# A change to a kernel

A Trainium2 kernel in raw Bass. Each change is traced through the code before it is run; then its result is given, and at the end why.

## The inputs

From the reference program:

~~~python
kernel_name = 'mk_prb_d2_jaxref_r4_c7d531'
~~~

The reference program's inputs, by name, type and shape:

~~~text
L0_attn_hidden_states: float32 [4, 1024, 256]
L0_attn_alpha: float32 [1, 1, 256]
L0_attn_fc_w: float32 [256, 256]
L0_attn_fc_b: float32 [256]
L0_attn_fc_r_w: float32 [256, 256]
L0_attn_fc_r_b: float32 [256]
L0_attn_fc_i_w: float32 [256, 256]
L0_attn_fc_i_b: float32 [256]
L0_attn_fc_gate_w: float32 [256, 256]
L0_attn_fc_gate_b: float32 [256]
L0_attn_norm_w: float32 [256]
L0_attn_norm2_w: float32 [256]
L0_attn_mlp_gate_w: float32 [768, 256]
L0_attn_mlp_gate_b: float32 [768]
L0_attn_mlp_fc_w: float32 [768, 256]
L0_attn_mlp_fc_b: float32 [768]
L0_attn_out_w: float32 [256, 768]
L0_attn_out_b: float32 [256]
L0_ffn_fast_b: float32 [16, 16]
L0_ffn_w_fc: float32 [1024, 256]
L0_ffn_w_proj: float32 [256, 1024]
L0_ffn_u: float32 [1024, 16]
L0_ffn_v: float32 [16, 256]
L0_ffn_gate: float32 []
L1_attn_norm_w: float32 [256]
L1_attn_skip_w: float32 [512, 256]
L1_attn_in_w: float32 [512, 256]
L1_attn_conv_w: float32 [512, 4]
L1_attn_conv_b: float32 [512]
L1_attn_wd1: float32 [64, 512]
L1_attn_wd2: float32 [512, 64]
L1_attn_wd2_b: float32 [512]
L1_attn_wB: float32 [16, 512]
L1_attn_wC: float32 [16, 512]
L1_attn_A_log: float32 [512, 16]
L1_attn_W_D: float32 [512]
L1_attn_out_w: float32 [256, 512]
L1_ffn_gate_w: float32 [256, 8]
L1_ffn_gate_b: float32 [8]
L1_ffn_w1: float32 [8, 256, 2048]
L1_ffn_b1: float32 [8, 2048]
L1_ffn_w2: float32 [8, 1024, 256]
L1_ffn_b2: float32 [8, 256]
~~~

## The kernel

This version passes the check below. Parts that the changes do not touch are left out, as marked.

~~~python
import math
from contextlib import ExitStack
import concourse.bass as bass
from concourse import mybir
P = 128
F32 = mybir.dt.float32
F32R = mybir.dt.float32r
BF16 = mybir.dt.bfloat16
I32 = mybir.dt.int32
U32 = mybir.dt.uint32
ALU = mybir.AluOpType
ACT = mybir.ActivationFunctionType
AX_X = mybir.AxisListType.X
NTOK = 4096
SEQ = 1024
D = 256
KD = D // P
T = 512
NCH = NTOK // T
CPS = SEQ // T
SUB = T // P
MLP = 768
KM = MLP // P
HID = 1024
KH = HID // P
# ... lines 26 to 29 left out
BANKS = 8
# ... lines 31 to 42 left out
NE = 8
TOPK = 2
FF = 1024
KF = FF // P
NJ = NTOK // P
NPICK = TOPK * NJ
S = 256
# ... lines 50 to 53 left out
EXT = 4
REC = D + EXT
FMS = 4
def layer0(nc, dram):
    for name, shape in (("rec", (NSLOT, REC)), ("ext", (P, NJ, EXT))):
        dram[name] = nc.dram_tensor("scratch_" + name, shape, F32, kind="Internal").ap()
# ... lines 60 to 66 left out
    with ExitStack() as ctx:
        def sb(name, shape, dt=F32):
            return ctx.enter_context(nc.sbuf_tensor(name, shape, dt))
        def sem(name):
            return ctx.enter_context(nc.semaphore(name))
        bank = [ctx.enter_context(nc.psum_tensor(f"bank{i}", [P, T], F32)) for i in range(BANKS)]
# ... lines 73 to 78 left out
        brow = sb("brow", [P, D])
# ... lines 80 to 92 left out
        sp = sb("sp", [P, 3, KD])
# ... lines 94 to 100 left out
        xn1 = sb("xn1", [P, SUB, D])
# ... lines 102 to 135 left out
        drained = [sem(f"drained{i}") for i in range(BANKS)]
# ... lines 137 to 151 left out
        s_ln = sem("s_ln")
# ... lines 153 to 168 left out
        def wait_filled(eng, g, c):
            b, i = place[g]
            eng.wait_ge(filled[b], c * uses + (uses + i + 1))
        def wait_drained(eng, g, c):
            b, i = place[g]
            eng.wait_ge(drained[b], c * uses + (uses + i + 1))
# ... lines 175 to 291 left out
            def decay(c):
                for k in range(KD):
                    wait_drained(act, f"R{k}", c)
                    if k == 0:
                        act.wait_ge(s_scan, (c + 1) * KD + KD)
                    act.activation(aT[:, k], rT[:, k], ACT.Exp, scale=ca[:, k:k + 1]).then_inc(s_a, 1)
# ... lines 298 to 346 left out
            def step(ins, then_wait=True):
                ins.then_inc(s_prep, 1)
                n[0] += 1
                if then_wait:
                    dve.wait_ge(s_prep, n[0])
# ... lines 352 to 495 left out
        def _(pe):
# ... lines 497 to 503 left out
            for a in range(2):
                for k in range(KD):
                    last = mm(bank[1 + a][:], inv_d[:], wabs[:, k, a], start=(k == 0), stop=(k == KD - 1))
            last.then_inc(p_prep, 1)
            wabs = abs_j.rearrange("p k (a n) -> p (k a) n", a=2)
            for k in range(KH):
                last = mm(bank[3][:, 0:D], inv_h[:], wabs[:, k], start=(k == 0), stop=(k == KH - 1))
            last.then_inc(p_prep, 1)
            pe.wait_ge(s_prep, LOWZ_STEP)
            for k in range(KD):
                for a in range(2):
                    last = mm(bank[4 + 2 * k + a][:], low_z[:, k * P:(k + 1) * P], low_u[:, a * T:(a + 1) * T],
# ... lines 516 to 519 left out
            first = order.index("XT0")
# ... lines 521 to 525 left out
            def product(g, w, cols, rhs, nk, c, ready=None):
# ... lines 527 to 532 left out
                for k in range(nk):
                    if ready is not None:
                        ready(1, k)
                    last = mm(ps(g)[:], w[0][:, k, cols], rhs[1][:, k], start=False, stop=(k == nk - 1))
                inc_filled(last, g)
            def turn(g, src, k, c):
                wait_bank(pe, g, c)
                for s in range(SUB):
                    last = pe.transpose(ps(g)[:, s * P:(s + 1) * P], src[:, s, k * P:(k + 1) * P], ident[:])
# ... lines 542 to 563 left out
            with pe.Fori(0, NCH) as c:
# ... lines 565 to 571 left out
                for m in range(KH):
                    if m == FMS:
                        wait_bank(pe, "MS", c)
                        for k in range(KD):
                            pe.wait_ge(s_sq, c * KD + (k + 1))
                            last = mm(ps("MS")[:], inv_d[:], sq[:, k], start=(k == 0), stop=(k == KD - 1))
# ... lines 578 to 585 left out
                for j in range(2):
                    wait_bank(pe, f"O{j}", c)
                    for s in (2 * j, 2 * j + 1):
                        cols = slice(s * P, (s + 1) * P)
# ... lines 590 to 597 left out
                        for m in range(KM):
                            if s == 0:
                                wait_drained(pe, f"MF{m}", c)
                            last = mm(out, mT[:, m, cols], w_o[:, m], start=False, stop=(s % 2 == 1 and m == KM - 1),
# ... lines 602 to 610 left out
                for s in range(SUB):
                    for k in range(KD):
                        if s == 0:
                            wait_drained(pe, f"N{k}", c)
                        last = mm(ps("L")[:, s * 8:(s + 1) * 8], xn1T[:, k, s * P:(s + 1) * P], gw[:, k],
# ... lines 616 to 619 left out
E_IN = 512
KE = E_IN // P
NST = 16
DR = 64
TAPS = 4
PAD = TAPS - 1
# ... lines 626 to 628 left out
for _name, _n in (("norm_w", KD), ("conv_w", KE * TAPS), ("conv_b", KE), ("dt_b", KE), ("A_log", KE * NST),
                  ("W_D", KE)):
    V1[_name] = _at
    _at += _n
NV1 = _at
def mamba(nc, dram):
    HALF = KE // 2
    NB = 5
    NA = 4
    NG = 4
    NU = 2 * NST
# ... lines 640 to 646 stand in the diff
        p = q - 1 if g[0] == "O" else q + 2 if g[:2] == "IN" else q + 1
# ... lines 648 to 653 stand in the diff
    with ExitStack() as ctx:
        def sb(name, shape, dt=F32):
            return ctx.enter_context(nc.sbuf_tensor("m_" + name, shape, dt))
        def sem(name):
            return ctx.enter_context(nc.semaphore("m_" + name))
        y = ctx.enter_context(nc.psum_tensor("m_y", [P, HALF, T], F32))
        da = [ctx.enter_context(nc.psum_tensor(f"m_da{i}", [P, T], F32)) for i in range(NA)]
        cb = ctx.enter_context(nc.psum_tensor("m_cb", [P, T], F32))
        rb = ctx.enter_context(nc.psum_tensor("m_rb", [P, T], F32))
        dram["held"] = ExitStack()
        first = dram["held"].enter_context(nc.sbuf_tensor("m_first", [P, KE * (PAD + 2 * T) + 2 * KD * E_IN], F32))
        w_first = dram["held"].enter_context(nc.semaphore("m_w_first"))
        dram["first"], dram["w_first"] = first, w_first
        xpad = first[:, 0:KE * (PAD + 2 * T)].rearrange("p (e t) -> p e t", e=KE)
        w_si = first[:, KE * (PAD + 2 * T):].rearrange("p (k n) -> p k n", k=KD)
# ... lines 669 to 671 left out
        w_dt = sb("w_dt", [DR, E_IN])
# ... lines 673 to 677 left out
        xr = sb("xr", [P, KD, T])
        xres = xr[:].rearrange("p k t -> p (k t)").rearrange("p (s d) -> p s d", d=D)
        spare = sb("spare", [P, 4, KE, T])
        cv, ez, w, lw = spare[:, 1], spare[:, 1], spare[:, 2], spare[:, 3]
        y1 = [[spare[:, 0, 0:HALF], spare[:, 0, HALF:KE]], [sb("y1", [P, HALF, T])[:]] * 2]
        bcr = spare[DR:DR + 2 * NST, 1, KE - 1]
        pk = spare[:, 2:4]
        xs = [sb(f"xs{h}", [P, KE, T]) for h in range(2)]
        sk = [sb(f"sk{h}", [P, KE, T]) for h in range(2)]
        dl = [sb(f"dl{h}", [P, KE, T]) for h in range(2)]
        ux = [sb(f"ux{h}", [P, KE, T]) for h in range(2)]
        drb = sb("drb", [DR + 2 * NST, T])
        dr = drb[0:DR]
        brow = drb[DR:DR + 2 * NST]
        bc3 = [sb(f"bc3{h}", [3 * 2 * NST, T], BF16) for h in range(2)]
        bc2 = spare[DR:DR + 2 * NST, 1, KE - 2].bitcast(BF16)[:, 0:T]
        diag = sb("diag", [P, KE, P])
        bb = sb("bb", [P, 2, NG, T])
        work = sb("work", [P, NB + 4, HALF, T])
        bx, hc = work[:, 0:NB], work[:, NB:NB + 4]
        rows = sb("rows", [P, 2, REC])
        hh = sb("hh", [P, 2, HALF, T])
        mo = sb("mo", [P, 2, D])
# ... lines 701 to 706 stand in the diff
            n = math.prod(shape[1:])
            at = used[0]
            used[0] += n
            assert used[0] <= plan.shape[1]
            flat = plan[0:shape[0], at:at + n]
            if dt is not F32:
                flat = flat.bitcast(dt)
            names = "abc"[:len(shape) - 1]
            return flat.rearrange(f"p ({' '.join(names)}) -> p {' '.join(names)}", **dict(zip(names, shape[1:])))
        lg, m8, i8 = part([P, NJ, NE]), part([P, NJ, 8]), part([P, NJ, 8], U32)
        pick, oh, wts, ex = part([P, TOPK, NJ]), part([P, NPICK, NE]), part([P, TOPK, NJ]), part([P, 3, NJ])
        upper, ones, io_e, io_m, io_t = part([P, P]), part([P, P]), part([P, NE]), part([P, TMAX]), part([1, NT])
        tot, incl, cmp = part([P, NE, NPICK]), part([P, NE, NPICK]), part([P, NE, TMAX])
        nt, tend, base, dstf = part([P, NE]), part([P, NE]), part([P, NE]), part([P, NPICK])
        before, cmpt, texf, tex = part([P, NPICK, NE]), part([1, NT, NE]), part([1, NT]), part([1, NT], I32)
        ext = part([P, NJ, EXT])
# ... lines 723 to 728 stand in the diff
        b_in = [sem(f"b_in{i}") for i in range(2)]
        rows_in, picks_out = [sem(f"rows_in{i}") for i in range(2)], [sem(f"picks_out{i}") for i in range(2)]
        s_id, s_sel, s_pad, s_prep, s_A = sem("s_id"), sem("s_sel"), sem("s_pad"), sem("s_prep"), sem("s_A")
        filled, drained = sem("filled"), sem("drained")
        s_xp, s_pk, s_sum, s_cv, s_silu = sem("s_xp"), sem("s_pk"), sem("s_sum"), sem("s_cv"), sem("s_silu")
        s_row, s_ez, s_ln, s_wm, s_c, s_lw, s_dl, s_ux = (sem("s_row"), sem("s_ez"), sem("s_ln"), sem("s_wm"), sem("s_c"),
# ... lines 735 to 737 left out
        s_y1, s_diag, s_hi, s_res, s_mid, s_low = (sem("s_y1"), sem("s_diag"), sem("s_hi"), sem("s_res"), sem("s_mid"),
                                                   sem("s_low"))
        block = ctx.enter_context(nc.Block())
        def wait_filled(eng, g, p):
            eng.wait_ge(filled, turn[g, p] + 1)
        def wait_drained(eng, g, p):
            eng.wait_ge(drained, turn[g, p] + 1)
        def conv_w(e, k):
            at = V1["conv_w"] + e * TAPS + k
            return vec[:, at:at + 1]
        def column(name, e):
            return vec[:, V1[name] + e:V1[name] + e + 1]
        def region(p, e):
            at = PAD + (p % 2) * T
            return xpad[:, e, at:at + T]
        w_loads = [(w_x[:, :, 0:DR], dram["w_x"][:, :, 2 * NST:2 * NST + DR]),
                   (w_x[:, :, DR:DR + 2 * NST], dram["w_x"][:, :, 0:2 * NST]), (w_dt[:], dram["w_dt"]),
                   (w_out[:], dram["w_out"])]
        @block.sync
        def _(sp):
            sp.dma_start(lg, dram["logits"]).then_inc(lg_in, 16)
            sp.dma_start(vec[:], dram["vec1"]).then_inc(vec_in, 16)
            sp.dma_start(w_si, dram["w_si"]).then_inc(w_si_in, 16)
# ... lines 761 to 771 stand in the diff
                wait_filled(sp, "SK3", p - 1)
                sp.dma_start(xr[:], dram["xrT"][p * P:(p + 1) * P]).then_inc(xr_in, 16)
            def load_res(p):
                if p + 2 < NCH:
                    wait_filled(sp, "SK3", p + 2)
                if p > 0:
                    wait_filled(sp, "O1", p - 1)
                sp.dma_start(xres, dram["x1p"][p * T:(p + 1) * T, :].rearrange("(s p) d -> p s d", p=P)).then_inc(res_in, 16)
            def store_b(p):
                sp.wait_ge(s_row, p + 1)
                sp.dma_start(bT[p], brow[0:NST]).then_inc(b_out, 16)
            def load_b(G):
                p, j = G // 8, G % 4
                if p >= NCH:
                    return
                if G % 8 == 0:
                    sp.wait_ge(b_out, 16 * (p + 1))
                if G >= 2:
                    sp.wait_ge(s_bx, (G - 1) * NG)
                src = bT[p:p + 1, j * NG:(j + 1) * NG, :].to_broadcast([P, NG, T])
                sp.dma_start(bb[:, G % 2], src).then_inc(b_in[G % 2], 16)
            def store_rows(p, j):
# ... lines 794 to 815 stand in the diff
                load_b(8 * q + 2)
                load_b(8 * q + 3)
                more_rows(32 * q + 0)
                if q > 0:
                    load_res(q - 1)
                load_b(8 * q + 4)
# ... lines 822 to 824 left out
                if q + 2 < NCH:
                    if q > 0:
                        wait_filled(sp, "O1", q - 1)
                    load_xr(q + 2)
# ... lines 829 to 848 left out
            at = T + NTOK - T
            sp.dma_start(dram["mo"][at:at + 2 * P, :].rearrange("(s p) d -> p s d", p=P), mo[:]).then_inc(mo_out, 16)
            wait_drained(sp, "O1", NCH - 1)
            at = T + NTOK - 2 * P
            sp.dma_start(dram["mo"][at:at + 2 * P, :].rearrange("(s p) d -> p s d", p=P), mo2).then_inc(mo_out, 16)
            sp.wait_ge(mo_out, 32 * NCH)
        @block.gpsimd
        def _(pool):
            identity(pool, ident, s_id)
            pool.memset(sel[:], 0.0).then_inc(s_sel, 1)
            for k in range(3):
                pool.wait_ge(s_sel, k + 1)
                pool.affine_select(out=sel[:], in_=sel[:], compare_op=ALU.not_equal, fill=1.0, base=-(2 * NST * k + NST),
                                   pattern=[[-1, NST]], channel_multiplier=1).then_inc(s_sel, 1)
            pool.memset(xpad[:, :, 0:PAD], 0.0).then_inc(s_pad, 1)
            pool.memset(ones, 1.0).then_inc(s_c0, 1)
            pool.wait_ge(s_c0, 1)
            pool.affine_select(out=upper, in_=ones, compare_op=ALU.is_gt, fill=0.0, base=0, pattern=[[1, P]],
                               channel_multiplier=-1).then_inc(s_c0, 1)
            pool.iota(io_e, pattern=[[1, NE]], base=0, channel_multiplier=0,
                      allow_small_or_imprecise_dtypes=True).then_inc(s_c0, 1)
# ... lines 870 to 875 stand in the diff
                taps = pk[:, e % 2]
                pool.wait_ge(s_pk, (p * KE + e + 1) * TAPS)
                pool.tensor_tensor(taps[:, 0:2], taps[:, 0:2], taps[:, 2:4], ALU.add).then_inc(s_sum, 1)
                pool.wait_ge(s_sum, p * KE + e + 1)
                pool.tensor_tensor(cv[:, e], taps[:, 0], taps[:, 1], ALU.add).then_inc(s_cv, 1)
            def alone(q, n):
# ... lines 882 to 888 stand in the diff
            def times_x(p, j):
                cols = slice(HALF * j, HALF * (j + 1))
                pool.wait_ge(s_dl, 2 * p + j + 1)
                pool.wait_ge(s_silu, 2 * p + 1)
                pool.tensor_tensor(ux[p % 2][:, cols], dl[p % 2][:, cols], xs[p % 2][:, cols], ALU.mult).then_inc(s_ux, 1)
            def extra(q, n):
                p = q + 1
                if n == 2 and q >= 1:
                    times_x(q, 1)
                if p >= NCH or p < 0:
                    return
                if n in (1, 4, 7, 10):
                    conv(p, n // 3)
                if n == 17:
                    pool.wait_ge(s_row, p + 1)
                    pool.wait_ge(s_hi, p + 1)
                    alone(q, n)
                    pool.tensor_tensor(bcr, brow, bc3[p % 2][DR:DR + 2 * NST], ALU.subtract).then_inc(s_res, 1)
                    pool.wait_ge(s_res, p + 1)
                if n == 21:
                    pool.wait_ge(s_mid, 2 * p + 2)
                    alone(q, n)
                    pool.tensor_tensor(bc3[p % 2][0:2 * NST], bcr, bc2, ALU.subtract).then_inc(s_low, 1)
                    pool.wait_ge(s_low, p + 1)
                if p == 0:
                    return
                if n in (24, 29):
                    j = (n - 24) // 5
                    cols = slice(HALF * j, HALF * (j + 1))
                    pool.wait_ge(s_wm, 4 * p + 2 * j + 2)
                    pool.tensor_tensor(w[:, cols], ez[:, cols], w[:, cols], ALU.subtract).then_inc(s_c, 1)
                if n in (26, 30):
                    j = (n - 26) // 4
                    cols = slice(HALF * j, HALF * (j + 1))
                    pool.wait_ge(s_c, 2 * p + j + 1)
                    pool.wait_ge(s_ln, p + 1)
                    pool.tensor_tensor(lw[:, cols], lw[:, cols], w[:, cols], ALU.add).then_inc(s_lw, 1)
                if n in (27, 31):
                    j = (n - 27) // 4
                    cols = slice(HALF * j, HALF * (j + 1))
                    pool.wait_ge(s_lw, 2 * p + j + 1)
                    pool.tensor_tensor(dl[p % 2][:, cols], lw[:, cols], dl[p % 2][:, cols], ALU.add).then_inc(s_dl, 1)
                if n == 28:
                    times_x(p, 0)
            def inputs(u):
                q, n = u // NU, u % NU
                if n % NST == 0:
                    pool.wait_ge(s_ux, 2 * q + n // NST + 1)
# ... lines 937 to 942 stand in the diff
                slot = bb[:, (u // NG) % 2, n % NG:n % NG + 1]
                pool.tensor_tensor(bx[:, u % NB], ux[q % 2][:, cols], slot.to_broadcast([P, HALF, T]), ALU.mult).then_inc(s_bx, 1)
            for n in range(NU):
                extra(-1, n)
# ... lines 947 to 969 stand in the diff
            act.activation(A[:], vec[:, V1["A_log"]:V1["A_log"] + KE * NST], ACT.Exp).then_inc(s_prep, 1)
            act.wait_ge(s_id, 2)
            for e in range(KE):
# ... lines 973 to 979 stand in the diff
                    act.wait_ge(s_dl, 2 * p)
                if p * KE + e >= 2:
                    act.wait_ge(s_cv, p * KE + e - 1)
                at = (p % 2) * T
                for k in (0, 1) if half == 0 else (2,):
                    act.activation(pk[:, e % 2, k], xpad[:, e, at + k:at + k + T], ACT.Copy, scale=conv_w(e, k)).then_inc(s_pk, 1)
                if half == 1:
                    act.activation(pk[:, e % 2, PAD], region(p, e), ACT.Identity, scale=conv_w(e, PAD),
                                   bias=column("conv_b", e)).then_inc(s_pk, 1)
            def take_skip(p, e):
# ... lines 990 to 996 stand in the diff
                act.activation(xs[p % 2][:], cv, ACT.Silu).then_inc(s_silu, 1)
                act.activation(sk[p % 2][:], sk[p % 2][:], ACT.Silu).then_inc(s_silu, 1)
            def take_rows(p):
                wait_filled(act, "BD", p)
                if p >= 1:
                    act.wait_ge(b_out, 16 * p)
                    act.wait_ge(s_low, p)
                if p >= 2:
                    act.wait_ge(s_cb, (p - 1) * NU)
                act.activation(brow, rb[DR:DR + 2 * NST], ACT.Copy).then_inc(s_row, 1)
                act.activation(bc3[p % 2][DR:DR + 2 * NST, :], rb[DR:DR + 2 * NST], ACT.Copy).then_inc(s_hi, 1)
                act.activation(dr, rb[0:DR], ACT.Copy).then_inc(drained, 1)
            def take_rest(p):
                act.wait_ge(s_res, p + 1)
                act.activation(bc2, bcr, ACT.Copy).then_inc(s_mid, 1)
                act.wait_ge(s_mid, 2 * p + 1)
                act.activation(bc3[p % 2][2 * NST:4 * NST, :], bc2, ACT.Copy).then_inc(s_mid, 1)
            def take_step(p, e):
                wait_filled(act, f"DT{e}", p)
                if e == HALF:
                    act.wait_ge(s_low, p + 1)
                if p >= 2:
                    act.wait_ge(s_exp, (p - 1) * NU * HALF)
# ... lines 1020 to 1026 left out
            def extra(q, n):
                p, p2 = q + 1, q + 2
                if 0 <= p2 < NCH:
                    if n in (26, 28, 30):
                        take_in(p2, (n - 26) // 2)
                if 0 <= p < NCH:
                    if n == 0:
                        take_in(p, 3)
                    if n < 12 and n % 3 < 2:
                        taps(p, n // 3, n % 3)
                    if n in (2, 4, 6, 8):
                        take_skip(p, (n - 2) // 2)
                if q > 0 and n in (10, 12):
                    take_out(q - 1, (n - 10) // 2)
                if 0 <= p < NCH:
                    if n == 12:
                        silu(p)
                    if n == 16:
                        take_rows(p)
                    if n == 18:
                        take_rest(p)
                    if n in (18, 20, 22, 24):
                        take_step(p, (n - 18) // 2)
                    if n in (21, 25):
                        half = (n - 21) // 4
                        wait_drained(act, f"DT{2 * half + 1}", p)
                        both = ez[:, HALF * half:HALF * (half + 1)]
                        act.activation(both, both, ACT.Exp, scale=-1.0).then_inc(s_ez, 1)
                    if n == 25:
                        act.wait_ge(s_ez, 2 * p + 2)
                        act.activation(lw, ez, ACT.Ln, bias=1.0).then_inc(s_ln, 1)
                    if n in (22, 26):
                        half = (n - 22) // 4
                        both = slice(HALF * half, HALF * (half + 1))
                        act.wait_ge(s_ez, 2 * p + half + 1)
                        act.activation(w[:, both], ez[:, both], ACT.Identity, bias=1.0).then_inc(s_wm, 1)
                    if n in (23, 27):
                        half = (n - 23) // 4
                        both = slice(HALF * half, HALF * (half + 1))
                        act.wait_ge(s_wm, 4 * p + 2 * half + 1)
                        act.activation(w[:, both], w[:, both], ACT.Identity, bias=-1.0).then_inc(s_wm, 1)
            def decay(u, i):
                q, n = u // NU, u % NU
                if n % NST == 0 and i == 0:
                    act.wait_ge(s_dl, 2 * q + n // NST + 1)
                    act.wait_ge(s_A, 1)
                d = u * HALF + i
                if d >= NA:
                    act.wait_ge(s_scan, d - NA + 1)
                e = HALF * (n // NST) + i
                at = e * NST + n % NST
                act.activation(da[d % NA][:], dl[q % 2][:, e], ACT.Exp, scale=A[:, at:at + 1]).then_inc(s_exp, 1)
            def keep(u):
                q, n = u // NU, u % NU
                if q % 2 == 0:
                    act.wait_ge(s_scan, (u + 1) * HALF)
                    if q >= 2:
                        act.wait_ge(s_scan, (u - NU + 1) * HALF)
# ... lines 1085 to 1101 stand in the diff
                keep(u)
                if u + 2 < STEPS:
                    decay(u + 2, 1)
                extra(u // NU, u % NU)
            take_out(NCH - 1, 0)
            wait_filled(act, "O1", NCH - 1)
            act.activation(mo2, da[0][:].rearrange("p (s d) -> p s d", s=2), ACT.Copy).then_inc(drained, 1)
        @block.vector
        def _(dve):
            done = [0]
            def step(ins, wait=True):
                ins.then_inc(s_d, 1)
                done[0] += 1
                if wait:
                    dve.wait_ge(s_d, done[0])
# ... lines 1117 to 1128 left out
            dve.wait_ge(s_d, NJ)
            for j in range(NJ):
                step(dve.max_index(i8[:, j], m8[:, j], lg[:, j]), False)
            step(dve.tensor_tensor(ex[:, 0], m8[:, :, 1], m8[:, :, 0], ALU.subtract))
            step(dve.tensor_copy(pick, i8[:, :, 0:TOPK].rearrange("p j k -> p k j")))
            dve.wait_ge(s_c0, 6)
            picks = pick.rearrange("p k (j o) -> p (k j) o", o=1).to_broadcast([P, NPICK, NE])
            step(dve.tensor_tensor(oh, picks, over(io_e, NPICK), ALU.is_equal))
            dve.wait_ge(s_ex, 1)
            step(dve.tensor_scalar(ex[:, 2], ex[:, 1], 1.0, None, ALU.add))
            step(dve.reciprocal(wts[:, 0], ex[:, 2]))
            step(dve.tensor_tensor(wts[:, 1], ex[:, 1], wts[:, 0], ALU.mult))
            step(dve.tensor_copy(ext[:, :, 1], wts[:, 1]), False)
# ... lines 1142 to 1147 stand in the diff
                step(dve.tensor_tensor_scan(incl[:, e], onesrow, tot[:, e], 0.0, ALU.mult, ALU.add), False)
            dve.wait_ge(s_d, done[0])
            step(dve.tensor_tensor(cmp, over(io_m, NE), incl[:, :, NPICK - 1:NPICK].to_broadcast([P, NE, TMAX]), ALU.is_lt))
            step(dve.tensor_reduce(nt, cmp, AX_X, ALU.add))
            step(dve.tensor_tensor_scan(tend, ones[:, 0:NE], nt, 0.0, ALU.mult, ALU.add))
            step(dve.tensor_tensor(base, tend, nt, ALU.subtract))
            step(dve.tensor_scalar(base, base, float(S), None, ALU.mult))
            step(dve.tensor_tensor(incl, incl, tot, ALU.subtract))
            step(dve.tensor_tensor(before, ps_before.rearrange("p (a e) -> p a e", e=NE),
                                   incl.rearrange("p e a -> p a e"), ALU.add))
            step(dve.tensor_tensor(before, before, over(base, NPICK), ALU.add))
            step(dve.tensor_tensor(before, before, oh, ALU.mult))
            step(dve.tensor_reduce(dstf, before, AX_X, ALU.add))
            step(dve.tensor_copy(dst[:], dstf))
            step(dve.tensor_tensor(cmpt, io_t.rearrange("p (t o) -> p t o", o=1).to_broadcast([1, NT, NE]),
                                   over(tend[0:1, :], NT), ALU.is_ge))
# ... lines 1164 to 1176 stand in the diff
                dve.wait_ge(s_dl, j + 1)
                dve.wait_ge(s_silu, 1)
                dve.tensor_tensor(ux[0][:, cols], dl[0][:, cols], xs[0][:, cols], ALU.mult).then_inc(s_ux, 1)
            def finish(p, j):
                u = p * NU + (j + 1) * NST
                dve.wait_ge(s_y, u)
                if p >= 2 - j:
                    wait_filled(dve, "O1", p - 2 + j)
                dve.wait_ge(s_silu, 2 * p + 2)
                dve.tensor_tensor(y1[j][p % 2], y[:], sk[p % 2][:, HALF * j:HALF * (j + 1)], ALU.mult).then_inc(s_y1, 1)
            for u in range(STEPS):
                q, n = u // NU, u % NU
# ... lines 1189 to 1192 left out
                if u >= 2 and ((u - 2) // NU) % 2 == 0:
                    dve.wait_ge(s_carry, (u - 2) // NU // 2 * NU + (u - 2) % NU + 1)
                for i in range(HALF):
# ... lines 1196 to 1198 left out
                    dve.tensor_tensor_scan(hh[:, u % 2, i], da[d % NA][:], bx[:, u % NB, i],
                                           0.0 if q % 2 == 0 else carry[:, n % NST, e:e + 1], ALU.mult, ALU.add).then_inc(s_scan, 1)
                dve.wait_ge(s_cb, u + 1)
                dve.wait_ge(s_scan, (u + 1) * HALF)
# ... lines 1203 to 1206 left out
                dve.tensor_tensor(hc[:, u % 4], hh[:, u % 2],
                                  cb[:].rearrange("p (o t) -> p o t", o=1).to_broadcast([P, HALF, T]), ALU.mult).then_inc(s_hc, 1)
# ... lines 1209 to 1213 left out
        @block.tensor
        def _(pe):
            mm = pe.matmul
            pe.wait_ge(w_si_in, 16)
            pe.wait_ge(s_prep, 1 + KD)
            pe.wait_ge(s_id, 2)
            pe.wait_ge(s_sel, 4)
# ... lines 1221 to 1245 stand in the diff
                    pe.wait_ge(res_in, 16 * (p + 1))
                    for s in (2 * j, 2 * j + 1):
                        at = slice((s % 2) * D, (s % 2 + 1) * D)
                        mm(to[:, at], ident[:], xres[:, s], start=(s % 2 == 0), stop=False, skip_group_check=True)
                        for e in range(KE):
                            last = mm(to[:, at], y1[e // HALF][p % 2][:, e % HALF, s * P:(s + 1) * P], w_out[:, e],
                                      start=False, stop=(e == KE - 1 and s % 2 == 1), skip_group_check=True)
                last.then_inc(filled, 1)
            def pieces(q, n):
                if n in ahead:
                    p = chunk_of(ahead[n], q)
                    if p is not None:
                        piece(ahead[n], p)
            def spread(u):
                q, n = u // NU, u % NU
                if n == 0:
                    pe.wait_ge(s_low, q + 1)
                    pe.wait_ge(s_hi, q + 1)
                    pe.wait_ge(s_mid, 2 * q + 2)
                if u >= 1:
                    pe.wait_ge(s_hc, u)
                at = n % NST
# ... lines 1268 to 1278 left out
            for u in range(STEPS):
# ... lines 1280 to 1291 left out
                for i in range(HALF):
                    last = mm(y[:, i], ident[:], hc[:, u % 4, i], start=False, stop=(n % NST == NST - 1))
# ... lines 1294 to 1299 left out
D_STEPS = 2 * NJ + 3 + 6 + 1 + NE + 15
PAIRS = KF // 2
SPLITS = 2 * PAIRS
def experts(nc, dram):
    with ExitStack() as ctx:
        def sb(name, shape, dt=F32):
            return ctx.enter_context(nc.sbuf_tensor("e_" + name, shape, dt))
        def sem(name):
            return ctx.enter_context(nc.semaphore("e_" + name))
        NS = S // P
        HR = 4
        TURN_AT, ROWS_AT = 2, 4
        turned = [ctx.enter_context(nc.psum_tensor(f"e_turned{i}", [P, KD, S], F32)) for i in range(2)]
        hbank = [ctx.enter_context(nc.psum_tensor(f"e_h{i}", [P, 2, S], F32)) for i in range(HR)]
        obank = [ctx.enter_context(nc.psum_tensor(f"e_o{i}", [P, NS, D], F32)) for i in range(2)]
        ident = sb("ident", [P, P])
        tex = sb("tex", [1, NT], I32)
        first, w_first = dram["first"], dram["w_first"]
# ... lines 1318 to 1333 left out
        texb_in, s_texf, s_place, s_share, s_w, s_yw = (sem("texb_in"), sem("texf"), sem("place"), sem("share"), sem("w"),
# ... lines 1335 to 1341 left out
        s_turn, s_xT, s_h, s_sg, s_ac, s_o, s_y = (sem("turn"), sem("xT"), sem("h"), sem("sg"), sem("ac"), sem("o"),
                                                   sem("y"))
# ... lines 1344 to 1392 left out
        def _(sp):
# ... lines 1394 to 1399 left out
            def load_rows(t, i):
                sp.wait_ge(s_turn, t + 1)
                sp.wait_ge(s_w, t + 1)
                sp.dma_start(xg[i][:], dram["rec"][bass.ds(t * S, S), :].rearrange("(s p) d -> p s d", p=P)).then_inc(x_in[i], 16)
# ... lines 1404 to 1445 left out
        def _(act):
# ... lines 1447 to 1461 left out
            def tile(t, g, i, follows):
                act.wait_ge(b1_in[i], g * 16 + 16)
                for m in range(KF):
                    act.wait_ge(s_h, t * KF + (H0 + m + 1))
                    act.wait_ge(s_ac, t * KF + (AC0 + m - 1))
                    act.activation(sg[:, m % 2], hbank[m % HR][:, 1], ACT.Silu,
                                   bias=b1[i][:, KF + m:KF + m + 1]).then_inc(s_sg, 1)
# ... lines 1469 to 1481 left out
        def _(dve):
# ... lines 1483 to 1493 left out
            def low(t, i, mm):
# ... lines 1495 to 1497 left out
                both = slice(2 * mm, 2 * mm + 2)
# ... lines 1499 to 1538 left out
        def _(pe):
            mm = pe.matmul
            pe.wait_ge(s_id, 2)
            def turn(t, g, i):
# ... lines 1543 to 1545 left out
                for k in range(KD):
                    for s in range(NS):
                        last = pe.transpose(turned[i][:, k, s * P:(s + 1) * P], xg[i][:, s, k * P:(k + 1) * P], ident[:])
                last.then_inc(s_turn, 1)
            def first(t, i, m):
# ... lines 1551 to 1553 left out
                for j in range(2):
                    cols = slice(j * FF + m * P, j * FF + (m + 1) * P)
                    for k in range(KD):
                        for p, (w, x) in enumerate(((w1h, xTh), (w1h, xTl), (w1l, xTh))):
                            last = mm(hbank[m % HR][:, j], w[i][:, k, cols], x[i][:, k],
# ... lines 1559 to 1631 left out
    dram = {n: nc.dram_tensor("in_" + n, v.shape, F32, kind="ExternalInput").ap() for n, v in arrays.items()}
# ... lines 1633 to 1637 left out
    dram = dict(dram)
# ... lines 1639 to 1642 left out
        dram[name] = nc.dram_tensor("scratch_" + name, shape, dt, kind="Internal").ap()
# ... lines 1644 to 1648 left out
~~~

## The check

Each version is built for the chip and then run in the instruction-level simulator with its race detector on. The run must end, and the outputs must be finite and agree with the reference within bounds. A version can fail by a data race, a semaphore race, a deadlock, NaN or inf, wrong values, a read of memory that it has not written, or a refusal by the build. The simulator fills memory that was never written with NaN and refuses most reads of bytes that still belong to an earlier tile.

## Change 1, to the kernel above

~~~diff
--- before.py
+++ after.py
@@ -640,7 +640,8 @@
     STEPS = NCH * NU
     C0 = DR + NST
     AHEAD = 3
-    PRE = 14
+    PRE = 8
+    JPRE = PRE // TOPK
     ahead = {2 * k: g for k, g in enumerate(("SK0", "SK1", "SK2", "SK3", "O0", "O1", None, "BD", "DT0", "DT1", "DT2", "DT3",
                                              "IN0", "IN1", "IN2", "IN3")) if g}
     def chunk_of(g, q):
@@ -648,6 +649,7 @@
         return p if 0 <= p < NCH else None
     slots = [(-2, n) for n in range(24, NU)] + [(q, n) for q in range(-1, NCH) for n in range(NU)]
     order = [(ahead[n], chunk_of(ahead[n], q)) for q, n in slots if n in ahead and chunk_of(ahead[n], q) is not None]
+    store_at = [u for u in range(STEPS) if u % 9 in (2, 6)]
     order += [("O0", NCH - 1), ("O1", NCH - 1)]
     turn = {key: k for k, key in enumerate(order)}
     bT = nc.dram_tensor("scratch_bT", (NCH, NST, T), F32, kind="Internal").ap()
@@ -701,6 +703,7 @@
         mo2 = hh[:, 0, 0].rearrange("p (s d) -> p s d", d=D)
         dst = sb("dst", [P, NPICK], I32)
         carry = sb("carry", [P, NST, KE])
+        rows_pre = work[:, NB - 2:NB].rearrange("p a b t -> p (a b t)")[:, 0:JPRE * REC].rearrange("p (j d) -> p j d", d=REC)
         plan = hc.rearrange("p a b t -> p (a b t)")
         used = [0]
         def part(shape, dt=F32):
@@ -723,6 +726,8 @@
         onesrow = ones[:, 0:NPICK]
         ps_before, ps_total = y[:, 0], y[:, 1]
         res_in = sem("res_in")
+        pre_in, s_place, pre_out = sem("pre_in"), sem("s_place"), sem("pre_out")
+        s_part, s_dr, s_ln0, s_relu = sem("s_part"), sem("s_dr"), sem("s_ln0"), sem("s_relu")
         vec_in, w_si_in = sem("vec_in"), sem("w_si_in")
         lg_in, s_c0, s_d, s_ex, s_mm, s_out = sem("lg_in"), sem("c0"), sem("d"), sem("ex"), sem("mm"), sem("plan_out")
         w_in, xr_in, mo_out, b_out = sem("w_in"), sem("xr_in"), sem("mo_out"), sem("b_out")
@@ -761,11 +766,11 @@
             sp.dma_start(xr[:], dram["xrT"][0:P]).then_inc(xr_in, 16)
             for tile, src in w_loads:
                 sp.dma_start(tile, src).then_inc(w_in, 16)
+            sp.dma_start(rows_pre[:, :, 0:D],
+                         dram["xn1"][0:JPRE * P, :].rearrange("(j p) d -> p j d", p=P)).then_inc(pre_in, 16)
             def load_rows(j):
-                if j >= NJ:
-                    return
-                if j >= 2:
-                    sp.wait_ge(picks_out[j % 2], 16 * TOPK * (j // 2))
+                if j >= JPRE + 2:
+                    sp.wait_ge(picks_out[j % 2], 16 * TOPK * ((j - JPRE) // 2))
                 sp.dma_start(rows[:, j % 2, 0:D], dram["xn1"][j * P:(j + 1) * P, :]).then_inc(rows_in[j % 2], 16)
                 sp.dma_start(rows[:, j % 2, D:REC], dram["ext"][:, j, :]).then_inc(rows_in[j % 2], 16)
             def load_xr(p):
@@ -794,22 +799,20 @@
                 wait_drained(sp, f"O{j}", p)
                 at = T + p * T + 2 * j * P
                 sp.dma_start(dram["mo"][at:at + 2 * P, :].rearrange("(s p) d -> p s d", p=P), mo[:]).then_inc(mo_out, 16)
-            sp.wait_ge(s_d, D_STEPS)
+            load_xr(1)
+            store_b(0)
+            load_b(0)
+            load_b(1)
+            sp.wait_ge(s_d, D_STEPS + 1)
             sp.dma_start(dram["ext"], ext).then_inc(s_out, 16)
             sp.dma_start(dram["tex"], tex).then_inc(s_out, 16)
             sp.wait_ge(s_out, 32)
             sp.dma_start(tex0[:], dram["tex"][0:1, 0:1]).then_inc(tex0_in, 16)
-            load_rows(0)
-            load_rows(1)
-            load_xr(1)
-            store_b(0)
-            load_b(0)
-            load_b(1)
-            for j in range(2, PRE // TOPK + 1):
-                load_rows(j)
+            load_rows(JPRE)
+            load_rows(JPRE + 1)
             def more_rows(at):
-                for j in range(PRE // TOPK + 1, NJ):
-                    first = 5 * (TOPK * j - PRE) + 2
+                for j in range(JPRE + 2, NJ):
+                    first = store_at[TOPK * j - PRE]
                     if at + 8 <= first < at + 16:
                         load_rows(j)
             for q in range(NCH):
@@ -870,6 +873,7 @@
             pool.iota(io_m, pattern=[[S, TMAX]], base=0, channel_multiplier=0,
                       allow_small_or_imprecise_dtypes=True).then_inc(s_c0, 1)
             pool.iota(ext[:, :, 0].bitcast(I32), pattern=[[P, NJ]], base=T, channel_multiplier=1).then_inc(s_c0, 1)
+            pool.iota(rows_pre[:, :, D].bitcast(I32), pattern=[[P, JPRE]], base=T, channel_multiplier=1).then_inc(s_place, 1)
             pool.iota(io_t, pattern=[[1, NT]], base=0, channel_multiplier=0,
                       allow_small_or_imprecise_dtypes=True).then_inc(s_c0, 1)
             def conv(p, e):
@@ -882,7 +886,8 @@
                 pool.wait_ge(s_cv, (q + 2) * KE)
                 if q >= 0:
                     pool.wait_ge(s_bx, min(q * NU + n + AHEAD + 1, STEPS))
-                    stores = [a // TOPK % 2 for a in range(PRE + (q * NU + n + 3) // 5)]
+                    pool.wait_ge(pre_out, 16 * PRE)
+                    stores = [a // TOPK % 2 for a in range(PRE, PRE + sum(v <= q * NU + n for v in store_at)) if a < NPICK]
                     for i in range(2):
                         if i in stores:
                             pool.wait_ge(picks_out[i], 16 * stores.count(i))
@@ -937,6 +942,8 @@
                 if n % NG == 0:
                     G = u // NG
                     pool.wait_ge(b_in[G % 2], 16 * (G // 2 + 1))
+                if u == NB - 2:
+                    pool.wait_ge(pre_out, 16 * PRE)
                 if u >= NB:
                     pool.wait_ge(s_scan, (u - NB + 1) * HALF)
                 cols = slice(HALF * (n // NST), HALF * (n // NST + 1))
@@ -947,23 +954,26 @@
             def spread_rows(a):
                 j, k = a // TOPK, a % TOPK
                 if k == 0:
-                    pool.wait_ge(rows_in[j % 2], 32 * (j // 2 + 1))
+                    pool.wait_ge(rows_in[j % 2], 32 * ((j - JPRE) // 2 + 1))
                 at = k * NJ + j
                 pool.indirect_dma_start(dram["rec"][:, :], bass.IndirectOffsetOnAxis(ap=dst[:, at:at + 1], axis=0),
                                         rows[:, j % 2, :], None).then_inc(picks_out[j % 2], 16)
-            pool.wait_ge(s_d, D_STEPS)
+            pool.wait_ge(s_d, D_STEPS + 1)
+            pool.wait_ge(pre_in, 16)
             for a in range(PRE):
-                spread_rows(a)
+                j, at = a // TOPK, a % TOPK * NJ + a // TOPK
+                pool.indirect_dma_start(dram["rec"][:, :], bass.IndirectOffsetOnAxis(ap=dst[:, at:at + 1], axis=0),
+                                        rows_pre[:, j, :], None).then_inc(pre_out, 16)
             for u in range(AHEAD):
                 inputs(u)
             for u in range(STEPS):
                 if u + AHEAD < STEPS:
                     inputs(u + AHEAD)
-                if u % 5 == 2 and PRE + u // 5 < NPICK:
-                    spread_rows(PRE + u // 5)
+                if u in store_at and PRE + store_at.index(u) < NPICK:
+                    spread_rows(PRE + store_at.index(u))
                 extra(u // NU, u % NU)
             for i in range(2):
-                pool.wait_ge(picks_out[i], 16 * NPICK // 2)
+                pool.wait_ge(picks_out[i], 16 * (NPICK - PRE) // 2)
         @block.scalar
         def _(act):
             act.wait_ge(vec_in, 16)
@@ -973,7 +983,7 @@
                 act.activation(diag[:, e], ident[:], ACT.Copy, scale=column("W_D", e)).then_inc(s_diag, 1)
             def take_in(p, e):
                 wait_filled(act, f"IN{e}", p)
-                act.activation(region(p, e), rb[:], ACT.Copy).then_inc(drained, 1)
+                act.activation(region(p, e), (da[e] if p == 0 else rb)[:], ACT.Copy).then_inc(drained, 1)
             def taps(p, e, half):
                 wait_drained(act, f"IN{e}", p)
                 if p >= 1:
@@ -990,7 +1000,7 @@
                 wait_filled(act, f"SK{e}", p)
                 if p >= 2:
                     act.wait_ge(s_y1, 2 * (p - 1))
-                act.activation(sk[p % 2][:, e], rb[:], ACT.Copy).then_inc(drained, 1)
+                act.activation(sk[p % 2][:, e], (cb if p == 0 and e % 2 else rb)[:], ACT.Copy).then_inc(drained, 1)
             def silu(p):
                 act.wait_ge(s_cv, (p + 1) * KE)
                 wait_drained(act, "SK3", p)
@@ -1085,17 +1095,57 @@
                     j = n // NST
                     act.activation(carry[:, n % NST, HALF * j:HALF * (j + 1)], hh[:, u % 2, :, T - 1], ACT.Copy).then_inc(s_carry, 1)
             act.wait_ge(s_pad, 1)
-            for q, n in slots[:8 + NU]:
-                if (q, n) == (-1, 27):
-                    extra(q, n)
-                    for u in range(2):
-                        decay(u, 0)
-                        decay(u, 1)
-                    continue
-                extra(q, n)
-                if (q, n) == (-2, 28):
+            def silu_part(e, signal):
+                act.wait_ge(s_cv, e + 1)
+                act.activation(xs[0][:, e], cv[:, e], ACT.Silu).then_inc(signal, 1)
+            def distance(e):
+                wait_filled(act, f"DT{e}", 0)
+                if e == HALF:
+                    act.wait_ge(s_low, 1)
+                act.activation(ez[:, e], da[e][:], ACT.Abs, bias=column("dt_b", e)).then_inc(drained, 2 if e == 0 else 1)
+            def smaller(j):
+                wait_drained(act, f"DT{HALF * j + 1}", 0)
+                both = ez[:, HALF * j:HALF * (j + 1)]
+                act.activation(both, both, ACT.Exp, scale=-1.0).then_inc(s_ez, 1)
+            for e in range(KE):
+                take_in(0, e)
+                taps(0, e, 0)
+                taps(0, e, 1)
+                if e == 0:
                     act.wait_ge(s_d, 2 * NJ + 1)
                     act.activation(ex[:, 1], ex[:, 0], ACT.Exp).then_inc(s_ex, 1)
+            take_skip(0, 0)
+            for e in range(1, KE):
+                take_skip(0, e)
+                silu_part(e - 1, s_part)
+            silu_part(KE - 1, s_silu)
+            wait_drained(act, "SK3", 0)
+            act.activation(sk[0][:], sk[0][:], ACT.Silu).then_inc(s_silu, 1)
+            wait_filled(act, "BD", 0)
+            act.activation(dr, rb[0:DR], ACT.Copy).then_inc(s_dr, 1)
+            act.activation(brow, rb[DR:DR + 2 * NST], ACT.Copy).then_inc(s_row, 1)
+            act.activation(bc3[0][DR:DR + 2 * NST, :], rb[DR:DR + 2 * NST], ACT.Copy).then_inc(s_hi, 1)
+            act.wait_ge(s_res, 1)
+            act.activation(bc2, bcr, ACT.Copy).then_inc(s_mid, 1)
+            act.wait_ge(s_mid, 1)
+            act.wait_ge(s_hi, 1)
+            act.activation(bc3[0][2 * NST:4 * NST, :], bc2, ACT.Copy).then_inc(s_mid, 1)
+            distance(0)
+            distance(1)
+            smaller(0)
+            distance(2)
+            distance(3)
+            smaller(1)
+            for j, signal in ((0, s_ln0), (1, s_ln)):
+                both = slice(HALF * j, HALF * (j + 1))
+                act.wait_ge(s_ez, j + 1)
+                act.activation(lw[:, both], ez[:, both], ACT.Ln, bias=1.0).then_inc(signal, 1)
+            take_in(1, 0)
+            for u in range(2):
+                decay(u, 0)
+                decay(u, 1)
+            take_in(1, 1)
+            take_in(1, 2)
             for u in range(STEPS):
                 if u + 2 < STEPS:
                     decay(u + 2, 0)
@@ -1142,6 +1192,8 @@
             step(dve.tensor_tensor(ext[:, :, 2], wts[:, 0], wts[:, 1], ALU.subtract), False)
             step(dve.tensor_copy(ext[:, :, 3], pick[:, 0]), False)
             dve.wait_ge(s_d, done[0])
+            dve.wait_ge(s_place, 1)
+            step(dve.tensor_copy(rows_pre[:, :, D + 1:REC], ext[:, 0:JPRE, 1:EXT]), False)
             dve.wait_ge(s_mm, 2)
             step(dve.tensor_copy(tot, ps_total.rearrange("p (a e) -> p e a", e=NE)))
             for e in range(NE):
@@ -1164,13 +1216,26 @@
             step(dve.tensor_reduce(texf, cmpt, AX_X, ALU.add))
             step(dve.tensor_scalar(texf, texf, float(NE - 1), None, ALU.min))
             step(dve.tensor_copy(tex, texf))
-            assert done[0] == D_STEPS, done[0]
+            assert done[0] == D_STEPS + 1, done[0]
             for j in range(2):
                 cols = slice(HALF * j, HALF * (j + 1))
+                for e in (HALF * j, HALF * j + 1):
+                    wait_filled(dve, f"DT{e}", 0)
+                    dve.tensor_scalar(dl[0][:, e], da[e][:], column("dt_b", e), 0.0, ALU.add, ALU.max).then_inc(s_relu, 1)
+                dve.wait_ge(s_ez, j + 1)
+                dve.tensor_scalar(w[:, cols], ez[:, cols], 1.0, None, ALU.add).then_inc(s_wm, 1)
+                dve.wait_ge(s_wm, 2 * j + 1)
+                dve.tensor_scalar(w[:, cols], w[:, cols], -1.0, None, ALU.add).then_inc(s_wm, 1)
                 dve.wait_ge(s_wm, 2 * j + 2)
                 dve.tensor_tensor(w[:, cols], ez[:, cols], w[:, cols], ALU.subtract).then_inc(s_c, 1)
+            dve.wait_ge(s_relu, KE)
+            for j in range(2):
+                cols = slice(HALF * j, HALF * (j + 1))
                 dve.wait_ge(s_c, j + 1)
-                dve.wait_ge(s_ln, 1)
+                if j == 0:
+                    dve.wait_ge(s_ln0, 1)
+                else:
+                    dve.wait_ge(s_ln, 1)
                 dve.tensor_tensor(lw[:, cols], lw[:, cols], w[:, cols], ALU.add).then_inc(s_lw, 1)
                 dve.wait_ge(s_lw, j + 1)
                 dve.tensor_tensor(dl[0][:, cols], lw[:, cols], dl[0][:, cols], ALU.add).then_inc(s_dl, 1)
@@ -1221,25 +1286,36 @@
             pe.wait_ge(s_diag, KE)
             def piece(g, p):
                 to = da[0] if (g, p) == ("O1", NCH - 1) else rb
-                if turn[g, p] > 0 and to is rb:
+                if p == 0 and g in ("SK2", "SK3", "BD"):
+                    wait_drained(pe, {"SK2": "SK0", "SK3": "SK1", "BD": "SK2"}[g], 0)
+                elif p > 0 and to is rb:
                     pe.wait_ge(drained, turn[g, p])
                 if g[:2] in ("IN", "SK"):
                     e = int(g[2:])
                     if g == "IN0":
                         pe.wait_ge(xr_in, p * 16 + 16)
                     col = (E_IN if g[:2] == "IN" else 0) + e * P
+                    to = da[e] if (g[:2], p) == ("IN", 0) else cb if p == 0 and g in ("SK1", "SK3") else rb
                     for k in range(KD):
-                        last = mm(rb[:], w_si[:, k, col:col + P], xr[:, k], start=(k == 0), stop=(k == KD - 1))
+                        last = mm(to[:], w_si[:, k, col:col + P], xr[:, k], start=(k == 0), stop=(k == KD - 1))
                 elif g == "BD":
                     if p == 0:
                         pe.wait_ge(w_in, 16 * len(w_loads))
-                    pe.wait_ge(s_silu, 2 * p + 1)
+                    if p > 0:
+                        pe.wait_ge(s_silu, 2 * p + 1)
                     for e in range(KE):
+                        if p == 0 and e < KE - 1:
+                            pe.wait_ge(s_part, e + 1)
+                        elif p == 0:
+                            pe.wait_ge(s_silu, 1)
                         last = mm(rb[0:DR + 2 * NST, :], w_x[:, e], xs[p % 2][:, e], start=(e == 0), stop=(e == KE - 1))
                 elif g[:2] == "DT":
                     e = int(g[2:])
-                    wait_drained(pe, "BD", p)
-                    last = mm(rb[:], w_dt[:, e * P:(e + 1) * P], dr, start=True, stop=True)
+                    if p == 0:
+                        pe.wait_ge(s_dr, 1)
+                    else:
+                        wait_drained(pe, "BD", p)
+                    last = mm((da[e] if p == 0 else rb)[:], w_dt[:, e * P:(e + 1) * P], dr, start=True, stop=True)
                 else:
                     j = int(g[1:])
                     pe.wait_ge(s_y1, 2 * p + 2)
~~~

### Trace

1. Hunks in order.
- PRE 14→8, JPRE=4, `store_at` (u%9 in 2,6).
- `rows_pre` in bx slots 3 and 4; seven semaphores.
- SP: `rows_pre` load; `load_rows` starts at j=4; `load_xr(1)`, `store_b(0)`, `load_b(0/1)` precede the plan wait; `more_rows` uses `store_at`.
- Pool: iota into `rows_pre`; `alone`, `inputs` and `spread_rows` recounted; first 8 scatters from `rows_pre`.
- ACT: `take_in` for p=0 reads `da[e]`, odd `take_skip` reads `cb`; hand-written prologue.
- DVE: one more plan step; relu, +1 and −1 of chunk 0 moved there.
- PE: chunk 0 targets and waits changed.

2. Layout of `rows_pre`. `work[:, 3:5]` holds 2·2·512 = 2048 floats and 4·260 = 1040 are taken. `plan` is `hc`, slots 5 and up, so it is disjoint. The bytes of a row: DMA writes 0:256, Pool iota column 256 (T+p+128j, the same values as `ext` column 0), DVE 257:260 from `ext[:, 0:4, 1:4]`, shape [P,4,3] on both sides. DVE waits `done[0]` for the `ext` copies and `s_place`. Every column is written before use.

3. Readers of `rows_pre`. Pool waits `s_d` ≥ D_STEPS+1 and `pre_in` ≥ 16. The copy is issued with wait False, but the next `tot` step waits its count, and the assert matches one added step. Eight scatters raise `pre_out` by 16 each, and every wait asks for the full 128, so no partial count is trusted. The first bx write there is u=3, which has `if u == NB - 2: pool.wait_ge(pre_out, 16 * PRE)`. The 1040 floats reach into slot 4, written at u=4, later on the same queue. Closed.

4. Row counts. STEPS=256. `store_at` has 28·2 entries plus u=254, 57 in all; 56 are needed, the last at index 55, u=249. For j=4, `rows_in[0]` ≥ 32 (two DMAs). j=6 waits `picks_out[0]` ≥ 32, which is both picks of j=4, at u=2 and 6. j=7 waits for j=5's at 11 and 15. j=31 first stores at index 54, u=245. The final wait is 16·56//2 = 448; each parity has 14 rows × 2 × 16 = 448. `alone` counts v ≤ u, and the spread precedes `extra` in the same iteration, so it counts only issued stores.

5. Can `more_rows` block SP too long? j=6 has first=20 and loads in the call with at=8. It waits for u=6. In general the wait is for step first−14, which lies below at+2. After `more_rows(0)` comes `load_b(4)`, needed by inputs(16) in iteration 13. No cycle.

6. SP start. `load_xr(1)` waits SK3 of chunk 0, then `store_b(0)` waits `s_row`. ACT reaches `s_row` after `s_d` ≥ 2·NJ+1, which DVE reaches without SP's plan stores. `w_loads` and the `rows_pre` load are issued before. The plan DMAs come later, but nothing on the way to `s_row` needs them. The lines that guard `hc` against `ext` being stored are left out (1203 to 1206).

7. The `drained` ledger. Turns: IN0–3 0–3, SK0–3 4–7, BD 8, DT0–3 9–12, IN of chunk 1 from 13. ACT: four `take_in` →4, four `take_skip` →8, `distance(0)` adds 2 →10, `distance(1)` →11, 12, 13. `smaller(0)` waits DT1: 11. `smaller(1)` waits 13. PE's IN0 of chunk 1 waits 13, so BD's missing increment is made up. An increment of 2 on an ACT instruction: the Trainium skill's overview page says compute semaphores go by 1, and no printed line has another compute instruction adding 2. Whether the builder objects is not shown; the sum itself works.

8. PSUM reuse on PE. IN e goes to fresh `da[e]`. SK0 rb, SK1 cb. SK2 waits drained ≥5 (SK0 read), SK3 ≥6 (SK1 read), BD ≥7 (SK2 read). ACT reads with the same map, `cb if p == 0 and e % 2`. DT0 overwrites `da[0]` after `s_dr`, raised on ACT after all `take_in` reads. IN0 of chunk 1 overwrites rb after 13, behind the `brow` and `bc3` reads on strict-FIFO ACT. The first `spread` into cb waits `s_hi`, behind the SK3 read.

9. `da[e]` between ACT and DVE. `distance(e)` and DVE's `tensor_scalar` both read `da[e]` after only `wait_filled`. Question: is this a race? Both are reads, so bytes cannot go wrong by order; yet the Trainium skill's PSUM page reports that a ScalarE read and a VectorE read of one bank × quadrant at once collide. No line orders the two. DVE must first finish the long plan chain, while ACT must pass conv, silu, BD and the Pool residual; the timings are independent. Whether the checker counts read against read is not shown. This stays open as a risk.

10. The overwrite of `da` by `decay(0..1)`: it waits `s_dl` ≥ 1, and DVE issues `s_dl` only after `dve.wait_ge(s_relu, KE)`. All four DVE reads are done. Closed.

11. Shared `spare`. `silu_part(e)` waits `s_cv` ≥ e+1 and BD waits `s_part` 1..3, then `s_silu` 1. Pool's `bcr` write waits `s_row`, raised on ACT behind the reads of `cv`. ACT's `bc2` waits `s_res`; bc3's middle waits `s_mid` 1. `distance(2)` overwrites `bc2`'s row (row 2) after `s_low` ≥ 1, and `distance(3)` follows over `bcr`. w and lw overlap `pk`, whose Pool reads ended before `s_cv` = 4, which ACT's last `silu_part` awaited before `s_ez`.

12. DVE counts. `s_wm` goes 1,2,3,4 with waits 1,2,3,4; ACT's chunk 1 increments follow its `s_dl` waits, so they cannot mix. `s_ln0` covers lw half 0, `s_ln` half 1. `s_silu` totals 2. The arithmetic stays relu + ln(1+e) + (e−((1+e)−1)). The `tensor_scalar` has one PSUM tensor, a [P,1] scalar and an immediate, which is legal.

13. ACT's removed loop. Chunk 0's `extra` items are all replaced: IN0–3, taps, skips, silu, rows, rest, steps, ez, ln and wm. `take_in(1,0..2)` remain and `take_in(1,3)` comes at `extra(0,0)`. Taps 2 waits `s_cv` ≥ 1, which Pool gives once `s_pk` is 4; no cycle. PE's IN3 of chunk 1 needs drained 16, given by `take_in(1,2)`.

14. Weighing: every count and reuse traced closes. The riskiest new access by bytes is bx slot 3 over `rows_pre`, closed by the `pre_out` wait at u=3. Left over are the unordered ACT and DVE reads of `da[e]`, which the checker may or may not flag, and the increment of 2. The forecast is that the version passes.

Verdict before the run: it passes the check (chance of passing: 75 in 100).

### Result

The version failed with a data race.

~~~text
PsumBankConflict: PSUM bank conflict (core 0): Activation READ(m_da0) and the earlier DVE READ(m_da0) both use PSUM bank 2, partitions 0-31, and nothing orders them: the earlier instruction is DVE instruction #848 and engine Activation is only synchronized with DVE instructions through #816.
Prior Instruction I-5425 : DVE TensorScalarPtr wait:S[m_filled]>=10 out=[dt.float32@m_dl0_set:[[2048, 128], [1, 512]]] in=[dt.float32@m_da0_set:[[512, 128], [1, 512]], dt.float32@m_vec_set+22:[[94, 128], [1, 1]], 0] op0=AluOpType.add reverse0=False op1=AluOpType.max reverse1=False apply_transpose=False is_tensor_scalar_addr=False is_scalar_tensor_tensor=False is_tensor_tensor_scan=False negate_second_output=False  update:S[m_s_relu]++1
Current Instruction I-3089 : ACT Activation out=[dt.float32@m_spare_set+2048:[[8192, 128], [1, 512]]] in=[dt.float32@m_da0_set:[[512, 128], [1, 512]], dt.float32@m_vec_set+22:[[94, 128], [1, 1]], 1, 0] func=ActivationFunctionType.Abs  update:S[m_drained]+=2
~~~

## Trying a fix

Step 9 names this: DVE #848 and the ACT `Abs` both read `m_da0`, bank 2, after only `filled` ≥10; ACT knows DVE through #816. DVE should wait for ACT's `drained`. Separately, `elif p > 0` also dropped the guard on `rb` for chunk 0's O0/O1.

~~~diff
--- before.py
+++ after.py
@@ -1221,5 +1221,5 @@
                 cols = slice(HALF * j, HALF * (j + 1))
                 for e in (HALF * j, HALF * j + 1):
-                    wait_filled(dve, f"DT{e}", 0)
+                    wait_drained(dve, f"DT{e}", 0)
                     dve.tensor_scalar(dl[0][:, e], da[e][:], column("dt_b", e), 0.0, ALU.add, ALU.max).then_inc(s_relu, 1)
                 dve.wait_ge(s_ez, j + 1)
@@ -1289,5 +1289,5 @@
                 if p == 0 and g in ("SK2", "SK3", "BD"):
                     wait_drained(pe, {"SK2": "SK0", "SK3": "SK1", "BD": "SK2"}[g], 0)
-                elif p > 0 and to is rb:
+                elif (p > 0 or g[0] == "O") and to is rb:
                     pe.wait_ge(drained, turn[g, p])
                 if g[:2] in ("IN", "SK"):
~~~

`drained` reaches 10, 11, 12 and 13 after the four `Abs` reads, so each DVE read follows ACT's in its bank. Those reads need nothing from DVE after the plan, so no cycle appears. O0 and O1 of chunk 0 again wait until earlier `rb` readers finish; the ledger agrees from 13 on. What remains is a fault hidden behind the first message, in left-out lines or the rewritten prologue. Chance of passing: 84 in 100.

The patched version passed the check.

The run confirms that the check passes with both hunks, and the patched version was not run on a chip. The DVE hunk cures the reported fault: it orders the two reads and gives up their overlap within one bank. The `elif` hunk restores a wait that the change had dropped, but no run tested it alone, so its need rests on the code.

## Why change 1 failed

The rule is the message's own: two engines' reads of one PSUM bank on the same 32-partition quadrant need an order, and a shared wait on the producer gives none. Before the change, the printed DVE prologue read no DT bank, and `turn[g, p] > 0 and to is rb` guarded chunk 0's O groups.

A chip is exposed too: the Trainium skill's PSUM page measured such overlapping reads as `PSUM_COLLISION`, mostly with wrong data.

The trace in hindsight. Step 9 reached the exact pair, wrote "No line orders the two", and cited the chip's read-read collision. It then left the point open because "Whether the checker counts read against read is not shown". The missing order was already a finding. Its clause "bytes cannot go wrong by order" gave false comfort, since the cited page says that colliding readers mostly get wrong data. Step 14 wrongly weighed it as a mere risk.

Step 8 listed PE targets but never visited O0 and O1 of chunk 0, at turns 34 and 35. Under the two new branches neither gets a `drained` wait, though O0 follows SK3 of chunk 2 in `rb`. `load_res` waits only for SK3 to be filled, and `s_y1` says nothing of ACT's read of it. Walking `order` that far would have shown the gap.

The increment of 2 in step 7 did not stop the build: the message shows it in a built program, and the patched version keeps it and passes.

To carry over. When a change gives a second engine its own read of a PSUM bank on the same 32-partition quadrant, require an order between the two readers, since a shared wait on the producer does not order them. When a blanket wait is split by chunk and group, list every group that falls through both branches.
